# Image transformer layers with windowed, routed and banded attention and expert routing

A Trainium2 kernel in raw Bass, and a series of changes to it. Each change is traced through the code, then its result is given.

The kernel runs 1024 image tokens, in `T = 8` tiles of 128, through several attention layers and expert layers, with one program per engine and named semaphores between the programs. In the second attention, `n1`, the vector engine writes the indices of the chosen blocks to `topi`. For each tile the pool's `split_stacks` copies `KV = 4` key blocks from `kst` into `kfil` and four value blocks from `vaug` into `vfil`, both with two slots, and then writes the masked queries `qr`. The tensor engine takes scores, transposes and value products in one loop of lagged steps, while the vector and scalar engines evacuate PSUM. Order rests on semaphore counts: `n1_qm` rises once per tile, `n1_s` eight times and `n1_pv` twice.

## The inputs

The reference program's inputs, by name, type and shape:

~~~text
x: float32 [1, 32, 32, 128]
L0_conv_qkv_w: float32 [384, 128]
L0_conv_qkv_b: float32 [384]
L0_conv_proj_w: float32 [128, 128]
L0_conv_proj_b: float32 [128]
L0_conv_rpb: float32 [8, 13, 13]
L1_conv_wq_proj: float32 [128, 128]
L1_conv_bq_proj: float32 [128]
L1_conv_wk_proj: float32 [128, 128]
L1_conv_bk_proj: float32 [128]
L1_conv_wv_proj: float32 [128, 128]
L1_conv_bv_proj: float32 [128]
L1_conv_wq_a: float32 [128, 128]
L1_conv_bq_a: float32 [128]
L1_conv_wk_a: float32 [128, 128]
L1_conv_bk_a: float32 [128]
L1_conv_wv_a: float32 [128, 128]
L1_conv_bv_a: float32 [128]
L1_conv_wo_a: float32 [128, 128]
L1_conv_bo_a: float32 [128]
L1_conv_conv_w: float32 [5, 5, 128, 128]
L1_conv_conv_b: float32 [128]
L1_conv_ln1_g: float32 [128]
L1_conv_ln1_b: float32 [128]
L1_conv_ln2_g: float32 [128]
L1_conv_ln2_b: float32 [128]
L2_attn_Wqkv: float32 [128, 384]
L2_attn_Wproj: float32 [128, 128]
L2_attn_bproj: float32 [128]
L2_ffn_Wr: float32 [128, 8]
L2_ffn_br: float32 [8]
L2_ffn_ln_g: float32 [8, 128]
L2_ffn_ln_b: float32 [8, 128]
L2_ffn_W1: float32 [8, 128, 512]
L2_ffn_b1: float32 [8, 512]
L2_ffn_W2: float32 [8, 512, 128]
L2_ffn_b2: float32 [8, 128]
L3_attn_W_q: float32 [128, 64]
L3_attn_W_k: float32 [128, 64]
L3_attn_W_v: float32 [128, 64]
L3_attn_W_o: float32 [64, 128]
L3_attn_b_o: float32 [128]
L3_ffn_gate_w: float32 [128, 8]
L3_ffn_gate_b: float32 [8]
L3_ffn_w1: float32 [8, 128, 512]
L3_ffn_b1: float32 [8, 512]
L3_ffn_w2: float32 [8, 512, 128]
L3_ffn_b2: float32 [8, 128]
~~~

## The kernel

This version passes the check below. Parts that the changes do not touch are left out, as marked.

~~~python
from contextlib import ExitStack
import concourse.bass as bass
from concourse import mybir
P = 128
IMG = 32
T = IMG * IMG // P
N = T * P
HALF = 512
F32 = mybir.dt.float32
F32R = mybir.dt.float32r
U32 = mybir.dt.uint32
U8 = mybir.dt.uint8
ALU = mybir.AluOpType
ACT = mybir.ActivationFunctionType
AX = mybir.AxisListType
NEG = -1.0e30
FMAX = 3.4028234e38
NH8, HD8 = 8, 16
NH4, HD4 = 4, 32
KW = 7
REL = 2 * KW - 1
ROWS = P // IMG
LR = 3 * ROWS
KV = 4
HEADS = T * NH8
N0_EXP, N0_T, N0_V = 8, 12, 14
N1_EXP, N1_T, N1_V = 2, 5, 7
O_COPY, O_TURN, O_NORM, O_BACK, O_TURNED, O_PROJECT, O_ADD = 8, 9, 10, 11, 12, 13, 14
N0_ACT, N1_ACT = 4, 2
RADIUS = 32
U = 64
E = 8
FH = 512
FC = FH // P
CAP = 160
VEC = {}
# ... lines 37 to 41 left out
NVEC = sum(c for _, c in VEC.values())
ROWVEC = ["L0_conv_v_b", "L1_conv_bv_a", "L1_conv_bo_a", "L1_conv_ln1_g", "L1_conv_ln1_b", "L1_conv_ln2_g",
          "L1_conv_ln2_b", "L2_attn_bproj", "L3_attn_b_o"]
NROW = len(ROWVEC) * P + 2 * E
KINDS = {
# ... lines 47 to 89 left out
PLACE = {name: (kind, sum(c for _, c in names[:i])) for kind, names in KINDS.items() for i, (name, _) in enumerate(names)}
class Chain:
    def __init__(self, eng, sem):
        self.eng, self.sem, self.n = eng, sem, 0
    def __call__(self, ins):
        self.n += 1
        ins.then_inc(self.sem, 1)
        self.eng.wait_ge(self.sem, self.n)
def build(nc, A, out):
    with ExitStack() as ctx:
        def sb(name, shape, dt=F32):
            return ctx.enter_context(nc.sbuf_tensor(name, shape, dt))
        sems = {}
        def S(name):
            name = PLACE.get(name, (name, 0))[0]
            if name not in sems:
                sems[name] = ctx.enter_context(nc.semaphore(name))
            return sems[name]
        def at(name, k):
            return S(name), PLACE.get(name, (name, 0))[1] + k
        ps = ctx.enter_context(nc.psum_tensor("ps", [P, 8, HALF], F32))
# ... lines 111 to 159 left out
        VW = NH8 * (HD8 + 1) + 15
# ... lines 161 to 201 left out
        def row(name):
            k = ROWVEC.index(name) * P
            return rows[:, k:k + P]
        def col(name, i=0):
            k = VEC[name][0] + i
            return vcols[:, k:k + 1]
        def halves(t):
            return t[:, 0:HALF], t[:, HALF:N]
        def n0_lo(t):
            return max(t - 1, 0)
        def n0_hi(t):
            return min(t + 2, T)
        def n0_w(m):
            return P * (n0_hi(m // NH8) - n0_lo(m // NH8))
        def arena_s(t):
            return arena[:, 3072 * (t % 3):3072 * (t % 3) + 3072].rearrange("p (h k) -> p h k", h=NH8)
        def hid(e):
            return arena[:, 4096 * (e % 2):4096 * (e % 2) + 4096].rearrange("p (c n) -> p c n", c=FC)
        def by_act(m, every):
            return m % every == every - 1
        def copied(eng, name, m, every):
            if by_act(m, every):
                eng.wait_ge(*at(f"{name}_pta", (m + 1) // every))
            else:
                eng.wait_ge(*at(f"{name}_ptd", m + 1 - (m + 1) // every))
# ... lines 227 to 252 left out
        def _(pool):
            link = Chain(pool, S("pool_chain"))
            def select(ap, pattern, base, mult, op=ALU.is_ge, fill=0.0):
                return pool.affine_select(out=ap, in_=ap, pattern=pattern, base=base, channel_multiplier=mult,
                                          compare_op=op, fill=fill)
# ... lines 258 to 275 left out
            link(pool.memset(rmask[:, :, :], NEG))
            for r in range(ROWS):
                link(pool.memset(rmask[32 * r:32 * r + 32, 0, r + 1:r + 1 + KW], 0.0))
            link(pool.memset(rmask[:, 1, ROWS:ROWS + KW], 0.0))
            pool.memset(rmask[:, 2, 1:1 + KW], 0.0).then_inc(S("rmask_ready"), 1)
            pool.wait_ge(*at("rmask_ready", 1))
            def root(i, src, dst, n):
                pool.wait_ge(*at("var_ready", i + 1))
                pool.tensor_tensor(dst, src, nhalf[:, 0:n], ALU.pow).then_inc(S("root_ready"), 1)
                pool.wait_ge(*at("root_ready", i + 1))
            link(pool.memset(neglo[:, :], 0.0))
            for q in (1, 3):
                link(pool.memset(neglo[32 * q:32 * q + 32, 0:1], -1.0))
            pool.memset(neglo[64:128, 1:2], -1.0).then_inc(S("neglo_ready"), 1)
            pool.wait_ge(*at("neglo_ready", 1))
            def round_parts(name):
                for u in range(16):
                    pool.wait_ge(*at(f"{name}_xq" if u % 2 else f"{name}_xk", u // 2 + 1))
                    pool.tensor_copy(pT[:, 4 + u % 4, :].bitcast(F32R), pT[:, u % 4, :]).then_inc(S(f"{name}_xh"), 1)
                    pool.wait_ge(*at(f"{name}_xh", u + 1))
            root(0, gv[:, :], grs[:, :], 1)
            link(pool.memset(mask2[:, :], 1.0))
            for q in range(4):
                m = mask2[32 * q:32 * q + 32, :]
                link(select(m, [[-HD8, 2]], 0, 1))
                link(select(m, [[HD8, 2]], HD8 - 1, -1))
            link(pool.memset(mask4[:, :], 1.0))
            link(select(mask4[:, :], [[-HD4, NH4]], 0, 1))
            link(select(mask4[:, :], [[HD4, NH4]], HD4 - 1, -1))
            pool.memset(vaug[:, :, :], 1.0).then_inc(S("ones_cols"), 1)
            pool.wait_ge(*at("ones_cols", 1))
            def small_consts():
                link(pool.memset(ones[:, :], 1.0))
                link(pool.memset(upper[:, :], 1.0))
                link(select(upper[:, :], [[1, P]], 0, -1))
                link(pool.memset(band[:, :], 0.0))
                link(select(band[:, :], [[-1, P]], 0, 1, ALU.is_ge, NEG))
                link(select(band[:, :], [[1, P]], RADIUS, -1, ALU.is_ge, NEG))
                link(pool.memset(tril8[:, :, :], 1.0))
                link(select(tril8[:, :, :], [[1, E], [-1, E]], -1, 0))
                for i, v in enumerate((0.0, 10000.0, -10000.0)):
                    link(pool.memset(fills[:, i, :], v))
            def split_stacks(name):
                for t in range(T):
                    if t == 0:
                        pool.wait_ge(*at(f"{name}_st", 16))
                    if t >= 2:
                        pool.wait_ge(*at(f"{name}_s", NH8 * (t - 1)))
                    if name == "n1":
                        for j in range(KV):
                            r = pool.value_load(topi[t:t + 1, j:j + 1], min_val=0, max_val=T - 1)
                            pool.tensor_copy(kfil[:, t % 2, :, P * j:P * j + P],
                                             kst[:, :, bass.ds(r * P, P)]).then_inc(S("k_gathered"), 1)
                            pool.wait_ge(*at("k_gathered", KV * t + j + 1))
                            if t >= 2:
                                pool.wait_ge(*at("n1_pv", 2 * (t - 1)))
                            pool.tensor_copy(vfil[:, t % 2, j, :],
                                             vaug[:, bass.ds(r, 1), :]).then_inc(S("v_gathered"), 1)
                            pool.wait_ge(*at("v_gathered", KV * t + j + 1))
                    pool.tensor_tensor(qr[:, t % 2, :, :].rearrange("p (g a) n -> p g a n", a=2),
                                       qst[:, :, P * t:P * t + P].unsqueeze(2).broadcast_to([P, 4, 2, P]),
                                       mask2[:, :].unsqueeze(1).unsqueeze(3).broadcast_to([P, 4, 2, P]),
                                       ALU.mult).then_inc(S(f"{name}_qm"), 1)
                    pool.wait_ge(*at(f"{name}_qm", t + 1))
            def split_heads(name, src, mask, nh, scores, tiles=T):
                for t in range(tiles):
                    if t == 0:
                        for i in (0, 1):
                            pool.wait_ge(*at(f"{name}_q", i + 1))
                    if t >= 2:
                        pool.wait_ge(*at(scores, nh * (t - 1)))
                    pool.tensor_tensor(qm[:, t % 2, 0:nh, :],
                                       src[:, P * t:P * t + P].unsqueeze(1).broadcast_to([P, nh, P]),
                                       mask[:, :].unsqueeze(2).broadcast_to([P, nh, P]),
                                       ALU.mult).then_inc(S(f"{name}_qm"), 1)
                    pool.wait_ge(*at(f"{name}_qm", t + 1))
            round_parts("n0")
            small_consts()
            split_stacks("n0")
            pool.wait_ge(*at("n0_sr", HEADS))
            pool.memset(kvpad[:, :, :], 0.0).then_inc(S("kvpad_zero"), 1)
            pool.memset(vaug1[:, :, U:U + 1], 1.0).then_inc(S("ones_cols"), 1)
            root(1, gv[:, :], grs[:, :], 1)
            pool.wait_ge(*at("l1_kp", 2))
            pool.wait_ge(*at("l1_vp", 2))
            pool.wait_ge(*at("kvpad_zero", 1))
            for i in range(2):
                pool.tensor_tensor(kvpad[:, 2 + 16 * i:18 + 16 * i, 2:2 + IMG],
                                   halves(bT)[i].rearrange("p (r w) -> p r w", w=IMG),
                                   halves(cT)[i].rearrange("p (r w) -> p r w", w=IMG),
                                   ALU.add).then_inc(S("kvpad_ready"), 1)
            round_parts("n1")
            pool.wait_ge(*at("topi_ready", 1))
            pool.wait_ge(*at("l1_v", 2))
            pool.wait_ge(*at("conv_ps", 2))
            split_stacks("n1")
            pool.memset(vaug4[:, :, :, HD4:HD4 + 1], 1.0).then_inc(S("ones_cols"), 1)
            pool.wait_ge(*at("ones_cols", 3))
            root(2, ve[:, :], rstd[:, :], T)
            root(3, ve[:, :], rstd[:, :], T)
            root(4, ve[:, :], rstd[:, :], T)
            for t in range(0, T, 4):
                v = aK[:, t:t + 4, :]
                pool.wait_ge(*at("na_norm", t + 4))
                pool.tensor_tensor(v, v, row("L2_attn_bproj").unsqueeze(1).broadcast_to([P, 4, P]),
                                   ALU.add).then_inc(S("xb2_ready"), 1)
            split_heads("n2", aT, mask4, NH4, "n2_s")
            root(5, ve[:, :], rstd[:, :], T)
            root(6, ve[:, :], rstd[:, :], T)
            for e in range(E):
                dst = (bT, cT)[e % 2]
                if e == 0:
# ... lines 388 to 390 left out
                pool.tensor_scalar(dst[:, :], nT[:, :], col("L2_ffn_ln_g", e), col("L2_ffn_ln_b", e),
                                   ALU.mult, ALU.add).then_inc(S("m2_xe"), 1)
            root(7, ve[:, :], rstd[:, :], T)
            for t in range(0, T, 4):
                v = aK[:, t:t + 4, :]
                pool.wait_ge(*at("nc_norm", t + 4))
                link(pool.tensor_tensor(v, v, row("L3_attn_b_o").unsqueeze(1).broadcast_to([P, 4, P]), ALU.add))
                pool.tensor_tensor(v, v, bK[:, t:t + 4, :], ALU.add).then_inc(S("xb3_ready"), 1)
            root(8, ve[:, :], rstd[:, :], T)
        @block.scalar
        def _(act):
            def evac2(dst, banks, ready, done, bias=None):
                for i in range(2):
                    act.wait_ge(*at(ready, i + 1))
                    if bias is None:
                        ins = act.activation(halves(dst)[i], ps[:, banks[i], :], ACT.Copy)
                    else:
                        ins = act.activation(halves(dst)[i], ps[:, banks[i], :], ACT.Identity, bias=bias)
                    ins.then_inc(S(done), 1)
            def stack_keys(name):
                for k in range(8):
                    u = 2 * k
                    act.wait_ge(*at(f"{name}_st_ps", u + 1))
                    if u >= 4:
                        act.wait_ge(*at(f"{name}_st", u - 3))
                    act.activation(pT[:, u % 4, :], ps[:, u % 4, :], ACT.Identity,
                                   bias=col(f"{name}_k_b", k // 2)).then_inc(S(f"{name}_xk"), 1)
            act.wait_ge(*at("first_in", 16))
            stack_keys("n0")
            def evac_pT(name, m, w):
                act.wait_ge(*at(f"{name}_pt", m + 1))
                if m >= 8:
                    act.wait_ge(*at(f"{name}_pv", (m - 8) // 4 + 1))
                act.activation(pT[:, m % 8, 0:w], ps[:, 4 + m % 2, 0:w], ACT.Copy).then_inc(S(f"{name}_pta"), 1)
            def o_copy(name, t, bank, rows=P):
                act.wait_ge(*at(f"{name}_ot", t + 1))
                act.activation(oT[0:rows, P * t:P * t + P], ps[0:rows, bank, 0:P], ACT.Copy).then_inc(S(f"{name}_oT"), 1)
            def output_steps(name, s):
                t, r = divmod(s - O_COPY, NH8)
                if r == 0 and 0 <= t < T:
                    act.wait_ge(*at(f"{name}_pv", 2 * t + 2))
                    act.activation(vsb[:, :, :], ps[:, 6 + t % 2, 0:2 * P].rearrange("p (a n) -> p a n", a=2),
                                   ACT.Copy).then_inc(S(f"{name}_vc"), 1)
                t, r = divmod(s - O_TURNED, NH8)
                if r == 0 and 0 <= t < T:
                    o_copy(name, t, 6 + t % 2)
# ... lines 437 to 496 left out
            for s in range(T + 4):
# ... lines 498 to 504 left out
                if 0 <= t < T:
                    act.wait_ge(*at("n3_pt", 2 * t + 2))
                    if t >= 2:
                        act.wait_ge(*at("n3_pv", t - 1))
                    act.activation(pT[:, 2 * (t % 2) + 1, :], ps[:, 3, :], ACT.Copy).then_inc(S("n3_pta"), 1)
                if s >= 4:
                    o_copy("n3", s - 4, 4 + (s - 4) % 2, U)
# ... lines 512 to 514 left out
        def _(pe):
            def mm(dst, lhsT, rhs, start=True, stop=True):
                return pe.matmul(dst, lhsT, rhs, start=start, stop=stop, skip_group_check=True)
            def turn4(bank, srcs, cols=P, rows=P):
                for j, src in enumerate(srcs):
                    ins = pe.transpose(ps[0:rows, bank, cols * j:cols * j + cols], src, ident[0:cols, 0:cols])
                return ins
            def product(ready, banks, w, src, rows=P):
                for i in range(2):
                    mm(ps[0:rows, banks[i], :], w, halves(src)[i]).then_inc(S(ready), 1)
            def values(ready, banks, src, w, n):
                for t in range(T):
                    ins = mm(ps[:, banks[t // 4], n * (t % 4):n * (t % 4) + n], src[:, P * t:P * t + P], w)
                    if t % 4 == 3:
                        ins.then_inc(S(ready), 1)
            def tokens_to_channels(ready, banks, src, norm):
                for i in range(2):
                    pe.wait_ge(*at(norm, 4 * i + 4))
                    turn4(banks[i], [src[:, 4 * i + j, :] for j in range(4)]).then_inc(S(ready), 1)
            def bias_columns(part):
                if part == 0:
                    pe.wait_ge(*at("shift_ready", 1))
                    pe.wait_ge(*at("rpb_in", 16))
                if part:
                    pe.wait_ge(*at("tab_ready", 3))
                for jj in range(16):
                    for r in range(ROWS):
                        ins = mm(ps[32 * r:32 * r + 32, 4 + jj // 4, 128 * (jj % 4):128 * (jj % 4) + NH8 * LR],
                                 shift[:, 16 * part + jj, :], rpbT[:, :, 3 - r:3 - r + LR])
                ins.then_inc(S("bias_ps"), 1)
            bias_columns(0)
            def group_average(i, bank):
                if i == 0:
                    pe.wait_ge(*at("gavg_ready", 1))
                pe.wait_ge(*at("gn_stats", i + 1))
                mm(ps[:, bank, 0:2], gavg[:, :], ge[:, :]).then_inc(S("gn_avg"), 1)
# ... lines 551 to 554 left out
            def stack_products(name, k_src, k_w, q_src, q_w):
                for u in range(16):
                    w, src = (q_w, q_src) if u % 2 else (k_w, k_src)
                    g, i = divmod(u // 2, 2)
                    if u >= 4:
                        pe.wait_ge(*at(f"{name}_xq" if u % 2 else f"{name}_xk", (u - 4) // 2 + 1))
                    for q in range(4):
                        ins = mm(ps[32 * q:32 * q + 32, u % 4, :], w[:, 32 * g:32 * g + 32], halves(src)[i])
                    ins.then_inc(S(f"{name}_st_ps"), 1)
# ... lines 564 to 570 left out
            pe.wait_ge(*at("tab_ready", 6))
            pe.wait_ge(*at("ones_cols", 1))
            def attention(name, scores, s_free, t_lag, v_lag, srcs, values_of, every, project):
                for s in range(HEADS + v_lag + 17):
# ... lines 575 to 577 left out
                        for i in range(2):
                            ins = pe.transpose(ps[:, 6 + t % 2, P * i:P * i + P], vsb[:, i, :], ident[:, :])
                        ins.then_inc(S(f"{name}_vt"), 1)
                    t, r = divmod(s - v_lag - O_PROJECT, NH8)
                    if r == 0 and 0 <= t < T:
                        pe.wait_ge(*at(f"{name}_oT", t + 1))
                        project(t, ps[:, 6 + t % 2, 0:P]).then_inc(S(f"{name}_proj"), 1)
                    t, r = divmod(s - v_lag - O_BACK, NH8)
                    if r == 0 and 0 <= t < T:
                        pe.wait_ge(*at(f"{name}_o", t + 1))
                        pe.transpose(ps[:, 6 + t % 2, 0:P], oK[:, t % 2, :], ident[:, :]).then_inc(S(f"{name}_ot"), 1)
                    if s < HEADS:
                        t, h = divmod(s, NH8)
                        if h == 0:
                            pe.wait_ge(*at(f"{name}_qm", t + 1))
                        if s >= 4:
                            pe.wait_ge(*at(s_free, s - 3))
                        scores(t, h, ps[:, s % 4, :]).then_inc(S(f"{name}_s"), 1)
                    m = s - t_lag
                    if 0 <= m < HEADS:
                        pe.wait_ge(*at(f"{name}_p", m + 1))
                        if m >= 2:
                            copied(pe, name, m - 2, every)
                        turn4(4 + m % 2, srcs(m)).then_inc(S(f"{name}_pt"), 1)
                    m = s - v_lag
                    if 0 <= m < HEADS and m % 4 == 3:
                        t, h = divmod(m - 3, NH8)
                        for i in range(4):
                            copied(pe, name, m - 3 + i, every)
                        if h == 0 and t >= 2:
                            pe.wait_ge(*at(f"{name}_add", t - 1))
                        vs = values_of(t)
                        for j, v in enumerate(vs):
                            for i in range(4):
                                k = (HD8 + 1) * (h + i)
                                ins = mm(ps[32 * i:32 * i + 32, 6 + t % 2, P * (h // 4):P * (h // 4) + P], v[:, k:k + 32],
                                         pT[:, (m - 3 + i) % 8, P * j:P * j + P], start=j == 0, stop=j == len(vs) - 1)
                        ins.then_inc(S(f"{name}_pv"), 1)
            def n0_scores(t, h, bank):
                return mm(bank[:, 0:P * (n0_hi(t) - n0_lo(t))], qr[:, t % 2, h, :], kr[:, h // 2, P * n0_lo(t):P * n0_hi(t)])
            attention("n0", n0_scores, "n0_sr", N0_T, N0_V,
                      lambda m: [arena_s(m // NH8)[:, m % NH8, P * j:P * j + P] for j in range(n0_w(m) // P)],
                      lambda t: [vaug[:, k, :] for k in range(n0_lo(t), n0_hi(t))], N0_ACT,
                      lambda t, bank: mm(bank, w0[:, 3, :], oT[:, P * t:P * t + P]))
            group_average(1, 2)
            pe.wait_ge(*at("w1_in", 16))
            pe.wait_ge(*at("g1_norm", 2))
# ... lines 625 to 644 left out
            for i in range(2):
# ... lines 646 to 649 left out
                ins.then_inc(S("conv_ps"), 1)
            pe.wait_ge(*at("topi_ready", 1))
            for i in range(2):
                pe.wait_ge(*at("gT_ready", i + 1))
# ... lines 654 to 657 left out
            def n1_scores(t, h, bank):
                return mm(bank, qr[:, t % 2, h, :], kfil[:, t % 2, h // 2, :])
# ... lines 660 to 671 left out
            for s in range(T + 5):
# ... lines 673 to 700 left out
                if 0 <= t < T:
# ... lines 702 to 704 left out
                    mm(ps[:, 7, 0:P], oT[:, P * t:P * t + P], w2p[:, :]).then_inc(S("n2_proj"), 1)
            def router(pre, k, bank, src):
                for t in range(T):
                    ins = mm(ps[:, bank, E * t:E * t + E], src[:, P * t:P * t + P], rout[:, k, :])
                ins.then_inc(S(f"{pre}_lg_ps"), 1)
# ... lines 710 to 757 left out
            def m2_w(e, second):
                pe.wait_ge(*at("fw_in", 32))
# ... lines 760 to 814 left out
            def m3_w(e, second):
                pe.wait_ge(*at("fv_in", 2 * 16 * E))
            experts("m3", lambda e: nT, lambda e: None, m3_w)
        @block.vector
        def _(dve):
            link = Chain(dve, S("dve_chain"))
            normed = [0]
            def group_norm(i, bank, norm):
# ... lines 823 to 836 left out
                for k in range(2):
                    dve.tensor_scalar(halves(nT)[k], halves(xT)[k], gm[:, 0:1], grs[:, :],
                                      ALU.subtract, ALU.mult).then_inc(S(norm), 1)
            def token_stats(src, norm):
                for t in range(T):
                    dve.bn_stats(st[:, t, :], src[:, t, :]).then_inc(S(norm + "_st"), 1)
                for t in range(T):
                    dve.wait_ge(*at(norm + "_st", t + 1))
                    dve.bn_aggr(mv[:, t, :], st[:, t, :]).then_inc(S(norm + "_mv"), 1)
                dve.wait_ge(*at(norm + "_mv", T))
                dve.tensor_scalar(ve[:, :], mv[:, :, 1], 1e-5, None, ALU.add).then_inc(S("var_ready"), 1)
            def root_of_variance():
                normed[0] += 1
                dve.wait_ge(*at("root_ready", normed[0]))
            def layer_norm(src, dst, norm):
                token_stats(src, norm)
                root_of_variance()
                for t in range(T):
                    dve.tensor_scalar(dst[:, t, :], src[:, t, :], mv[:, t, 0:1], rstd[:, t:t + 1],
                                      ALU.subtract, ALU.mult).then_inc(S(norm), 1)
            dve.wait_ge(*at("x_in", 16))
            group_norm(0, 3, "g0_norm")
            dve.wait_ge(*at("rmask_ready", 1))
            def bias_tables(part):
                dve.wait_ge(*at("bias_ps", part + 1))
                x = ps[:, 4:8, :].rearrange("p b (q c) -> p (b q) c", c=128)[:, :, 0:NH8 * LR]
                x = x.rearrange("p j (h l) -> p h l j", l=LR)
                for k, (tab, l0, l1) in enumerate(((tab_i, 0, LR), (tab_t, ROWS, LR), (tab_b, 0, 8))):
                    for h in range(0, NH8, 4):
                        ins = dve.tensor_tensor(
                            tab[:, h:h + 4, :, 16 * part:16 * part + 16], x[:, h:h + 4, l0:l1, :],
                            rmask[:, k, l0:l1].unsqueeze(1).unsqueeze(3).broadcast_to([P, 4, l1 - l0, 16]), ALU.add)
                    ins.then_inc(S("tab_ready"), 1)
            bias_tables(0)
            def stack_queries(name):
                for u in range(16 + 3):
                    if u < 16 and u % 2:
# ... lines 874 to 876 left out
                        dve.tensor_scalar(pT[:, u % 4, :], ps[:, u % 4, :], col(f"{name}_q_b", u // 4), HD8 ** -0.5,
                                          ALU.add, ALU.mult).then_inc(S(f"{name}_xq"), 1)
                    v = u - 3
                    if v >= 0:
                        g, i = divmod(v // 2, 2)
                        dst = qst if v % 2 else kr if name == "n0" else kst
                        dve.wait_ge(*at(f"{name}_xh", v + 1))
                        dve.scalar_tensor_tensor(dst[:, g, HALF * i:HALF * i + HALF], pT[:, 4 + v % 4, :],
                                                 neglo[:, 1 - v % 2:2 - v % 2], pT[:, v % 4, :],
                                                 ALU.mult, ALU.add).then_inc(S(f"{name}_st"), 1)
            dve.wait_ge(*at("first_in", 16))
            dve.wait_ge(*at("neglo_ready", 1))
            stack_queries("n0")
            def evac_values(ready, done, banks, dst, bias=None):
                for i in range(2):
                    dve.wait_ge(*at(ready, i + 1))
                    d = dst(i)
                    w = d.shape[1] * d.shape[2] * d.shape[3]
                    src = ps[:, banks[i], 0:w].rearrange("p (t h d) -> p t h d", t=4, h=d.shape[2])
                    if bias is None:
                        ins = dve.tensor_copy(d, src)
                    else:
                        ins = dve.tensor_tensor(d, src, bias.rearrange("p (h d) -> p h d", d=HD8).unsqueeze(1)
                                                .broadcast_to(list(d.shape)), ALU.add)
                    ins.then_inc(S(done), 1)
            dve.wait_ge(*at("row_in", 16))
            def vaug_heads(i):
                v = vaug[:, 4 * i:4 * i + 4, 0:NH8 * (HD8 + 1)]
                return v.rearrange("p t (h d) -> p t h d", h=NH8)[:, :, :, 0:HD8]
            dve.wait_ge(*at("ones_cols", 1))
            evac_values("n0_v_ps", "n0_v", (0, 1), vaug_heads, row("L0_conv_v_b"))
            bias_tables(1)
            def evac_pT(name, m, w):
                dve.wait_ge(*at(f"{name}_pt", m + 1))
                if m >= 8:
                    dve.wait_ge(*at(f"{name}_pv", (m - 8) // 4 + 1))
                dve.tensor_copy(pT[:, m % 8, 0:w], ps[:, 4 + m % 2, 0:w]).then_inc(S(f"{name}_ptd"), 1)
            def normalise(name, t, bank, nh, hd, step=None):
                step = step or hd + 1
                o = ps[:, bank, 0:nh * step].rearrange("p (h d) -> p h d", h=nh)
                if t >= 2:
                    dve.wait_ge(*at(f"{name}_ot", t - 1))
                link(dve.reciprocal(rs[:, t % 2, 0:nh], o[:, :, hd]))
                dve.tensor_tensor(oK[:, t % 2, 0:nh * hd].rearrange("p (h d) -> p h d", h=nh), o[:, :, 0:hd],
                                  rs[:, t % 2, 0:nh].unsqueeze(2).broadcast_to([P, nh, hd]),
                                  ALU.mult).then_inc(S(f"{name}_o"), 1)
            dve.wait_ge(*at("tab_ready", 6))
            for s in range(HEADS + N0_V + 17):
                t, r = divmod(s - N0_V - O_ADD, NH8)
                if r == 0 and 0 <= t < T:
                    dve.wait_ge(*at("n0_proj", t + 1))
                    v = xT[:, P * t:P * t + P]
                    dve.scalar_tensor_tensor(v, ps[:, 6 + t % 2, 0:P], col("L0_conv_proj_b"), v,
                                             ALU.add, ALU.add).then_inc(S("n0_add"), 1)
                t, r = divmod(s - N0_V - O_NORM, NH8)
                if r == 0 and 0 <= t < T:
                    dve.wait_ge(*at("n0_vt", t + 1))
                    normalise("n0", t, 6 + t % 2, NH8, HD8, 32)
                if s < HEADS:
# ... lines 936 to 943 left out
                    dve.tensor_tensor_reduce(arena_s(t)[:, h, 0:w], ps[:, s % 4, 0:w],
                                             tab[:, h, :, :].rearrange("p l j -> p (l j)"), 1.0, -FMAX,
                                             ALU.add, ALU.max, mx[:, t % 2, h:h + 1]).then_inc(S("n0_sr"), 1)
                    if h == NH8 - 1:
                        dve.wait_ge(*at("n0_sr", s + 1))
                        dve.tensor_scalar(nmx[:, t, :], mx[:, t % 2, :], -1.0, None, ALU.mult).then_inc(S("n0_nmx"), 1)
                m = s - N0_T
                if 0 <= m < HEADS and not by_act(m, N0_ACT):
# ... lines 952 to 954 left out
            for i in range(2):
                dve.wait_ge(*at("l1_kp_ps", i + 1))
                dve.tensor_scalar(halves(bT)[i], ps[:, 2 + i, :], col("L1_conv_bk_proj"), None, ALU.add).then_inc(S("l1_kp"), 1)
            dve.wait_ge(*at("l1_qp", 2))
            dve.wait_ge(*at("l1_kp", 2))
            for i, src in enumerate((aT, bT)):
                dve.tensor_reduce(loc[:, i, :], src[:, :].rearrange("p (t n) -> p t n", t=T), AX.X,
                                  ALU.add).then_inc(S("loc_sum"), 1)
            dve.wait_ge(*at("loc_sum", 2))
            dve.tensor_scalar(loc[:, :, :], loc[:, :, :], 1.0 / P, None, ALU.mult).then_inc(S("loc_ready"), 1)
            stack_queries("n1")
            evac_values("l1_v_ps", "l1_v", (0, 1), vaug_heads, row("L1_conv_bv_a"))
            dve.wait_ge(*at("sloc_ps", 1))
            link(dve.tensor_copy(sloc[:, :], ps[0:T, 6, 0:T]))
            link(dve.max(top8[:, :], sloc[:, :]))
            dve.max_index(topi[:, :], top8[:, :], sloc[:, :]).then_inc(S("topi_ready"), 1)
            for ready, done, bank, dst, bias in (("x1t_ps", "x1_tok", 0, aK, "L1_conv_ln2_b"),
                                                 ("n1t_ps", "n1_tok", 2, bK, "L1_conv_bo_a"),
                                                 ("gt_ps", "g_tok", 6, cK, "L1_conv_ln1_b")):
                for i in range(2):
                    dve.wait_ge(*at(ready, i + 1))
                    dve.tensor_tensor(dst[:, 4 * i:4 * i + 4, :], ps[:, bank + i, :].rearrange("p (t c) -> p t c", t=4),
                                      row(bias).unsqueeze(1).broadcast_to([P, 4, P]), ALU.add).then_inc(S(done), 1)
            for s in range(HEADS + N1_V + 17):
                t, r = divmod(s - N1_V - O_ADD, NH8)
                if r == 0 and 0 <= t < T:
                    dve.wait_ge(*at("n1_proj", t + 1))
                    dve.tensor_tensor(bK[:, t, :], ps[:, 6 + t % 2, 0:P], bK[:, t, :], ALU.add).then_inc(S("n1_add"), 1)
                t, r = divmod(s - N1_V - O_NORM, NH8)
                if r == 0 and 0 <= t < T:
                    dve.wait_ge(*at("n1_vt", t + 1))
                    normalise("n1", t, 6 + t % 2, NH8, HD8, 32)
                if s < HEADS and s % 2 == 1:
                    dve.wait_ge(*at("n1_s", s + 1))
                    k = s // 2
                    if k >= 16:
                        dve.wait_ge(*at("n1_p", 2 * (k - 15)))
                    b = (s - 1) % 4
                    dve.tensor_reduce(nmx[:, k % 16, 0:2], ps[:, b:b + 2, :], AX.X, ALU.max,
                                      negate=True).then_inc(S("n1_nmx"), 1)
# ... lines 995 to 997 left out
            dve.wait_ge(*at("n1_add", T))
            def gained_norm(src, row_name, plus, dst, norm):
                token_stats(src, norm)
                for t in range(T):
                    dve.scalar_tensor_tensor(src[:, t, :], src[:, t, :], mv[:, t, 0:1], row(row_name),
                                             ALU.subtract, ALU.mult).then_inc(S(norm + "_gain"), 1)
                root_of_variance()
                for t in range(T):
                    dve.wait_ge(*at(norm + "_gain", t + 1))
                    dve.scalar_tensor_tensor(dst[:, t, :], src[:, t, :], rstd[:, t:t + 1], plus[:, t, :],
                                             ALU.mult, ALU.add).then_inc(S(norm), 1)
            gained_norm(bK, "L1_conv_ln1_g", cK, cK, "ln1_norm")
            dve.wait_ge(*at("ln1_norm", T))
            gained_norm(cK, "L1_conv_ln2_g", aK, aK, "ln2_norm")
            dve.wait_ge(*at("ln2_norm", T))
            layer_norm(aK, bK, "na_norm")
            for i in range(2):
                dve.wait_ge(*at("n2_q_ps", i + 1))
                dve.tensor_scalar(halves(aT)[i], ps[:, 2 + i, :], HD4 ** -0.5, None, ALU.mult).then_inc(S("n2_q"), 1)
            dve.wait_ge(*at("ones_cols", 3))
            evac_values("n2_v_ps", "n2_v", (6, 7), lambda i: vaug4[:, 4 * i:4 * i + 4, :, 0:HD4])
            dve.wait_ge(*at("xb2_ready", 2))
            for s in range(T + 5):
                if s < T:
                    dve.wait_ge(*at("n2_s", NH4 * (s + 1)))
                    if s >= 4:
                        dve.wait_ge(*at("n2_pt", s - 3))
                    v = pS[:, s % 4, :].rearrange("p (h k) -> p h k", h=NH4)
                    dve.tensor_tensor(v, ps[:, s % 2, :].rearrange("p (h k) -> p h k", h=NH4),
                                      band[:, :].unsqueeze(1).broadcast_to([P, NH4, P]), ALU.add).then_inc(S("n2_sr"), 1)
                    dve.wait_ge(*at("n2_sr", s + 1))
                    dve.tensor_reduce(nmx[:, s, 0:NH4], v, AX.X, ALU.max, negate=True).then_inc(S("n2_nmx"), 1)
                t = s - 1
                if 0 <= t < T:
                    dve.wait_ge(*at("n2_pt", t + 1))
                    if t >= 4:
                        dve.wait_ge(*at("n2_pv", t - 3))
                    dve.tensor_copy(pT[:, t % 4, :], ps[:, 2 + t % 2, :]).then_inc(S("n2_ptd"), 1)
                t = s - 2
                if 0 <= t < T:
# ... lines 1038 to 1040 left out
                if 0 <= t < T:
                    dve.wait_ge(*at("n2_proj", t + 1))
                    dve.tensor_tensor(aK[:, t, :], ps[:, 7, 0:P], aK[:, t, :], ALU.add).then_inc(S("n2_add"), 1)
            dve.wait_ge(*at("n2_add", T))
            def over_experts(v):
                return v.unsqueeze(2).broadcast_to([P, T, E])
# ... lines 1047 to 1063 left out
            def accumulate(pre, acc):
                for e in range(E):
                    for t in range(T):
                        if t % 4 == 0:
                            dve.wait_ge(*at(f"{pre}_fc2", 2 * e + t // 4 + 1))
                        if e:
                            dve.wait_ge(*at(f"{pre}_acc", T * (e - 1) + t + 1))
                        dve.scalar_tensor_tensor(acc[:, t, :], ps[:, 4 + 2 * (e % 2) + t // 4, P * (t % 4):P * (t % 4) + P],
                                                 cw[:, t, e:e + 1], acc[:, t, :],
                                                 ALU.mult, ALU.add).then_inc(S(f"{pre}_acc"), 1)
            layer_norm(aK, bK, "nb_norm")
            dve.wait_ge(*at("nb_norm", T))
# ... lines 1076 to 1080 left out
            link(dve.reciprocal(rsm[:, :], sm[:, :]))
            dve.tensor_tensor(cw[:, :, :], ex[:, :, :], over_experts(rsm[:, :]), ALU.mult).then_inc(S("m2_cw"), 1)
            for i in range(2):
                dve.wait_ge(*at("m2_b2_ps", i + 1))
                v = aK[:, 4 * i:4 * i + 4, :]
                dve.tensor_tensor(v, ps[:, 6 + i, :].rearrange("p (t c) -> p t c", t=4), v, ALU.add).then_inc(S("m2_b2"), 1)
            dve.wait_ge(*at("m2_b2", 2))
            accumulate("m2", aK)
            dve.wait_ge(*at("m2_acc", T * E))
            layer_norm(aK, bK, "nc_norm")
            for i in range(2):
                dve.wait_ge(*at("n3_q_ps", i + 1))
                dve.tensor_scalar(aT[0:U, HALF * i:HALF * i + HALF], ps[0:U, 2 + i, :], U ** -0.5, None,
                                  ALU.mult).then_inc(S("n3_q"), 1)
            evac_values("n3_v_ps", "n3_v", (6, 7), lambda i: vaug1[:, 4 * i:4 * i + 4, 0:U].unsqueeze(2))
            dve.wait_ge(*at("xb3_ready", 2))
            for s in range(T + 5):
# ... lines 1098 to 1101 left out
                if 0 <= t < T:
                    dve.wait_ge(*at("n3_pt", 2 * t + 1))
                    if t >= 2:
                        dve.wait_ge(*at("n3_pv", t - 1))
                    dve.tensor_copy(pT[:, 2 * (t % 2), :], ps[:, 2, :]).then_inc(S("n3_ptd"), 1)
                t = s - 2
                if 0 <= t < T:
# ... lines 1109 to 1111 left out
                if 0 <= t < T:
                    dve.wait_ge(*at("n3_proj", t + 1))
                    dve.tensor_tensor(aK[:, t, :], ps[:, 6 + t % 2, 0:P], aK[:, t, :], ALU.add).then_inc(S("n3_add"), 1)
            dve.wait_ge(*at("n3_add", T))
            layer_norm(aK, bK, "nd_norm")
# ... lines 1117 to 1125 left out
            dve.scalar_tensor_tensor(cw[:, :, :], ps[:, 3, 0:T * E].rearrange("p (t e) -> p t e", e=E), float(CAP) + 0.5,
                                     ex[:, :, :], ALU.is_lt, ALU.mult).then_inc(S("m3_cw"), 1)
            dve.wait_ge(*at("m3_cw", 1))
            dve.engine_nop().then_inc(S("m3_pos_read"), 1)
# ... lines 1130 to 1135 left out
            for t in range(T):
# ... lines 1137 to 1143 left out
                link(dve.copy_predicated(y, nanm[:, t, :], fills[:, 2, :]))
                dve.tensor_tensor(aK[:, t, :], aK[:, t, :], y, ALU.add).then_inc(S("y_ready"), 1)
def kernel(**inputs):
    import numpy as _np
# ... lines 1148 to 1150 left out
    def experts_first(w):
        return w.transpose(1, 0, 2)
    def experts_second(w):
        return w.reshape(E, FC, P, P).transpose(2, 0, 1, 3)
    def stacked(b):
        return _np.tile(b.reshape(4, 32), (1, 4)).reshape(4 * P)
# ... lines 1157 to 1178 left out
    for name, v in laid.items():
        v = _np.ascontiguousarray(v)
        arrays[f"in_{name}_dram"] = v
        args[name] = nc.dram_tensor(f"in_{name}_dram", v.shape, mybir.dt.from_np(v.dtype), kind="ExternalInput").ap()
    out = nc.dram_tensor("out_0_dram", (1, IMG, IMG, P), F32, kind="ExternalOutput").ap()
# ... lines 1184 to 1187 left out
~~~

## The check

Each version is built for the chip and then run in the instruction-level simulator with its race detector on. The run must end, and the outputs must be finite and agree with the reference within bounds. A version can fail by a data race (a PSUM bank conflict among them), a semaphore race, a deadlock, NaN or inf, wrong values, a read of memory that it has not written, or a refusal by the build. The simulator fills memory that was never written with NaN and refuses most reads of bytes that still belong to an earlier tile.

## Change 1, to the kernel above

~~~diff
--- before.py
+++ after.py
@@ -321,17 +321,6 @@
                         pool.wait_ge(*at(f"{name}_st", 16))
                     if t >= 2:
                         pool.wait_ge(*at(f"{name}_s", NH8 * (t - 1)))
-                    if name == "n1":
-                        for j in range(KV):
-                            r = pool.value_load(topi[t:t + 1, j:j + 1], min_val=0, max_val=T - 1)
-                            pool.tensor_copy(kfil[:, t % 2, :, P * j:P * j + P],
-                                             kst[:, :, bass.ds(r * P, P)]).then_inc(S("k_gathered"), 1)
-                            pool.wait_ge(*at("k_gathered", KV * t + j + 1))
-                            if t >= 2:
-                                pool.wait_ge(*at("n1_pv", 2 * (t - 1)))
-                            pool.tensor_copy(vfil[:, t % 2, j, :],
-                                             vaug[:, bass.ds(r, 1), :]).then_inc(S("v_gathered"), 1)
-                            pool.wait_ge(*at("v_gathered", KV * t + j + 1))
                     pool.tensor_tensor(qr[:, t % 2, :, :].rearrange("p (g a) n -> p g a n", a=2),
                                        qst[:, :, P * t:P * t + P].unsqueeze(2).broadcast_to([P, 4, 2, P]),
                                        mask2[:, :].unsqueeze(1).unsqueeze(3).broadcast_to([P, 4, 2, P]),
@@ -369,6 +358,7 @@
             pool.wait_ge(*at("l1_v", 2))
             pool.wait_ge(*at("conv_ps", 2))
             split_stacks("n1")
+            pool.wait_ge(*at("k_gathered", KV * T))
             pool.memset(vaug4[:, :, :, HD4:HD4 + 1], 1.0).then_inc(S("ones_cols"), 1)
             pool.wait_ge(*at("ones_cols", 3))
             root(2, ve[:, :], rstd[:, :], T)
@@ -606,6 +596,8 @@
                             copied(pe, name, m - 3 + i, every)
                         if h == 0 and t >= 2:
                             pe.wait_ge(*at(f"{name}_add", t - 1))
+                        if h == 0 and name == "n1":
+                            pe.wait_ge(*at("v_gathered", KV * (t + 1)))
                         vs = values_of(t)
                         for j, v in enumerate(vs):
                             for i in range(4):
@@ -968,6 +960,7 @@
             link(dve.tensor_copy(sloc[:, :], ps[0:T, 6, 0:T]))
             link(dve.max(top8[:, :], sloc[:, :]))
             dve.max_index(topi[:, :], top8[:, :], sloc[:, :]).then_inc(S("topi_ready"), 1)
+            dve.wait_ge(*at("topi_ready", 1))
             for ready, done, bank, dst, bias in (("x1t_ps", "x1_tok", 0, aK, "L1_conv_ln2_b"),
                                                  ("n1t_ps", "n1_tok", 2, bK, "L1_conv_bo_a"),
                                                  ("gt_ps", "g_tok", 6, cK, "L1_conv_ln1_b")):
@@ -975,7 +968,18 @@
                     dve.wait_ge(*at(ready, i + 1))
                     dve.tensor_tensor(dst[:, 4 * i:4 * i + 4, :], ps[:, bank + i, :].rearrange("p (t c) -> p t c", t=4),
                                       row(bias).unsqueeze(1).broadcast_to([P, 4, P]), ALU.add).then_inc(S(done), 1)
+            def gather_keys(t, j):
+                if t >= 2:
+                    dve.wait_ge(*at("n1_s", NH8 * (t - 1)))
+                r = dve.value_load(topi[t:t + 1, j:j + 1], min_val=0, max_val=T - 1)
+                dve.tensor_copy(kfil[:, t % 2, :, P * j:P * j + P],
+                                kst[:, :, bass.ds(r * P, P)]).then_inc(S("k_gathered"), 1)
+            for j in range(KV):
+                gather_keys(0, j)
             for s in range(HEADS + N1_V + 17):
+                t, r = divmod(s + NH8 - 2, NH8)
+                if r < KV and 0 < t < T:
+                    gather_keys(t, r)
                 t, r = divmod(s - N1_V - O_ADD, NH8)
                 if r == 0 and 0 <= t < T:
                     dve.wait_ge(*at("n1_proj", t + 1))
~~~

The change moves the gather into kfil from the pool engine to a vector-engine gather_keys, takes the gather into vfil out of split_stacks, and adds a tensor-engine wait on v_gathered. Two things are to be checked: whether each n1_scores read of kfil is ordered after the gather_keys writes for its tile, and whether vfil is filled and v_gathered reaches KV * (t + 1) for every tile.

For `n1` the tensor engine's score at `s = 0` reads `kfil[:, 0, 0, :]`. The wait printed ahead of it is `pe.wait_ge(*at(f"{name}_qm", t + 1))`, with value 1; the wait on `s_free` stands under `if s >= 4`. The pool increments `n1_qm` with its product into `qr`. In the kernel above, that product stood behind the tile's four key gathers and so vouched for them. Now `gather_keys(0, j)` on the vector engine is the writer, issued after `topi_ready` and after three groups of token copies. The pool's product needs `topi_ready`, not `k_gathered`, and `pool.wait_ge(*at("k_gathered", KV * T))` stands after `split_stacks("n1")`. The score can therefore read `kfil` while `gather_keys(0, 0)` is writing it, a data race.

The diff also deletes the copy into `vfil` together with its `v_gathered` increments, yet makes the tensor engine wait for `KV * (t + 1)`, 4 for tile 0. With a lag of `N1_V = 7` that wait is reached at `s = 10`. It is a second fault, a wait that is never met, but the unordered read at `s = 0` comes first.

Verdict: it fails with a data race.

Result: the version failed with a data race.

~~~text
RaceCondition: Single-core race (core 0)
READ(kr) without proper synchronization with prior op WRITE(kr) which is DVE instruction #307, but this READ is only synchronized with DVE instructions through #306.
Prior Instruction I-5504 : DVE TensorCopy out=[dt.float32r@kr_set:[[4096, 128], [512, 4], [1, 128]]] in=[dt.float32@arena_set:R[DVE_tmp_5511][[9216, 128], [1024, 4], [1, 128]]]  update:S[k_gathered]++1
Current Instruction I-2604 :  PE Matmult wait:S[queries_split]>=9 out=[dt.float32@ps_set:[[4096, 128], [1, 512]]] in=[dt.float32r@kr_set:[[4096, 128], [1, 512]], dt.float32r@qr_set:[[2048, 128], [1, 128]]] start_tensor_calc=True stop_tensor_calc=True tile_size=(128, 128) tile_position=(0, 0)  update:S[scores_ps]++1
~~~

## Change 2, to the kernel above

~~~diff
--- before.py
+++ after.py
@@ -288,6 +288,8 @@
                 link(pool.memset(neglo[32 * q:32 * q + 32, 0:1], -1.0))
             pool.memset(neglo[64:128, 1:2], -1.0).then_inc(S("neglo_ready"), 1)
             pool.wait_ge(*at("neglo_ready", 1))
+            def copy(dst, src):
+                return pool.tensor_scalar(dst, src, 1.0, 0.0, ALU.mult, ALU.add)
             def round_parts(name):
                 for u in range(16):
                     pool.wait_ge(*at(f"{name}_xq" if u % 2 else f"{name}_xk", u // 2 + 1))
@@ -369,6 +371,7 @@
             pool.wait_ge(*at("l1_v", 2))
             pool.wait_ge(*at("conv_ps", 2))
             split_stacks("n1")
+            pool.wait_ge(*at("k_gathered", KV * T))
             pool.memset(vaug4[:, :, :, HD4:HD4 + 1], 1.0).then_inc(S("ones_cols"), 1)
             pool.wait_ge(*at("ones_cols", 3))
             root(2, ve[:, :], rstd[:, :], T)
@@ -590,6 +593,8 @@
                         t, h = divmod(s, NH8)
                         if h == 0:
                             pe.wait_ge(*at(f"{name}_qm", t + 1))
+                            if name == "n1":
+                                pe.wait_ge(*at("k_gathered", KV * (t + 1)))
                         if s >= 4:
                             pe.wait_ge(*at(s_free, s - 3))
                         scores(t, h, ps[:, s % 4, :]).then_inc(S(f"{name}_s"), 1)
@@ -975,7 +980,18 @@
                     dve.wait_ge(*at(ready, i + 1))
                     dve.tensor_tensor(dst[:, 4 * i:4 * i + 4, :], ps[:, bank + i, :].rearrange("p (t c) -> p t c", t=4),
                                       row(bias).unsqueeze(1).broadcast_to([P, 4, P]), ALU.add).then_inc(S(done), 1)
+            def gather_keys(t, j):
+                if t >= 2:
+                    dve.wait_ge(*at("n1_s", NH8 * (t - 1)))
+                r = dve.value_load(topi[t:t + 1, j:j + 1], min_val=0, max_val=T - 1)
+                dve.tensor_copy(kfil[:, t % 2, :, P * j:P * j + P],
+                                kst[:, :, bass.ds(r * P, P)]).then_inc(S("k_gathered"), 1)
+            for j in range(KV):
+                gather_keys(0, j)
             for s in range(HEADS + N1_V + 17):
+                t, r = divmod(s + NH8 - 2, NH8)
+                if r < KV and 0 < t < T:
+                    gather_keys(t, r)
                 t, r = divmod(s - N1_V - O_ADD, NH8)
                 if r == 0 and 0 <= t < T:
                     dve.wait_ge(*at("n1_proj", t + 1))
~~~

The change adds a vector-engine gather_keys into kfil beside the pool's gather in split_stacks, with new pool and tensor-engine waits on k_gathered. Two things are to be checked: whether all writes to a kfil slot are ordered against each other and against n1_scores, and whether each k_gathered threshold is reached only by the gathers it stands for.

The pool still runs `pool.tensor_copy(kfil[:, t % 2, :, P * j:P * j + P],` in `split_stacks`, once `topi_ready`, `l1_v`, `conv_ps` and `n1_st` allow. The vector engine now runs `gather_keys(0, j)` into the same columns of slot 0. Its only wait stands under `if t >= 2`. The last waits ahead of the call are on `x1t_ps`, `n1t_ps` and `gt_ps`, which report tensor-engine results, not the pool's copy. After `topi_ready` neither engine waits for the other's copy, so the pool's write for `t = 0, j = 0` and the vector engine's write of the same bytes have no order. That is a data race. Both copy the same block; the race detector refuses the clash all the same.

Both engines also increment `k_gathered`, eight times per tile, while the pool waits for `KV * t + j + 1` and the tensor engine for `KV * (t + 1)`. A count of 4 may be two gathers from each engine. This second fault bears on waits that follow the first pair of writes, so the pair is met first.

Verdict: it fails with a data race.

Result: the version failed with a data race.

~~~text
RaceCondition: Single-core race (core 0)
WRITE(kr) without proper synchronization with prior op WRITE(kr) which is Pool instruction #99, but this WRITE is only synchronized with Pool instructions through #98.
Prior Instruction I-368 :  PL TensorCopy out=[dt.float32r@kr_set:[[4096, 128], [512, 4], [1, 128]]] in=[dt.float32@arena_set:R[Pool_tmp_375][[9216, 128], [1024, 4], [1, 128]]]  update:S[k_gathered]++1
Current Instruction I-6391 : DVE TensorCopy out=[dt.float32r@kr_set:[[4096, 128], [512, 4], [1, 128]]] in=[dt.float32@arena_set:R[DVE_tmp_6398][[9216, 128], [1024, 4], [1, 128]]]  update:S[k_gathered]++1
~~~

## Change 3, to the kernel above

~~~diff
--- before.py
+++ after.py
@@ -1014,7 +1014,6 @@
             for i in range(2):
                 dve.wait_ge(*at("n2_q_ps", i + 1))
                 dve.tensor_scalar(halves(aT)[i], ps[:, 2 + i, :], HD4 ** -0.5, None, ALU.mult).then_inc(S("n2_q"), 1)
-            dve.wait_ge(*at("ones_cols", 3))
             evac_values("n2_v_ps", "n2_v", (6, 7), lambda i: vaug4[:, 4 * i:4 * i + 4, :, 0:HD4])
             dve.wait_ge(*at("xb2_ready", 2))
             for s in range(T + 5):
~~~

The change removes the vector engine's wait on ones_cols before evac_values fills vaug4 with the n2 values. Two things are to be checked: whether the vector writes to vaug4 remain ordered after earlier uses of that memory, and whether the pool's memset of the ones column is complete before the tensor engine reads vaug4.

The removed line waited for `ones_cols` at 3. The pool increments it after `vaug`, after `vaug1` and, past `split_stacks("n1")`, with the memset of `vaug4[:, :, :, HD4:HD4 + 1]`. It then waits for 3 itself before it issues `root(2, ve[:, :], rstd[:, :], T)`, which brings `root_ready` to 3. On the vector engine `root_of_variance` adds one to `normed[0]` and waits for that count of `root_ready`. Two calls of `gained_norm` and `layer_norm(aK, bK, "na_norm")` stand ahead of `evac_values`, so `normed[0]` is at least 3 by then, whatever `group_norm` adds. That wait passes only after `root(2, ...)`. All that `ones_cols` at 3 stood for, the pool's gathers included, is therefore finished before the vector engine writes `vaug4`.

The memset fills column 32, and `evac_values` fills columns 0 to 31. Both `n2_v` increments come after `root_ready` at 3, hence after a memset whose completion the pool awaited. The tensor engine's lines are unchanged, and a read ordered behind `n2_v` finds the ones column complete.

Verdict: it passes the check.

Result: the version passed the check.

## Change 4, to the kernel above

~~~diff
--- before.py
+++ after.py
@@ -288,10 +288,12 @@
                 link(pool.memset(neglo[32 * q:32 * q + 32, 0:1], -1.0))
             pool.memset(neglo[64:128, 1:2], -1.0).then_inc(S("neglo_ready"), 1)
             pool.wait_ge(*at("neglo_ready", 1))
+            def copy(dst, src):
+                return pool.tensor_scalar(dst, src, 1.0, 0.0, ALU.mult, ALU.add)
             def round_parts(name):
                 for u in range(16):
                     pool.wait_ge(*at(f"{name}_xq" if u % 2 else f"{name}_xk", u // 2 + 1))
-                    pool.tensor_copy(pT[:, 4 + u % 4, :].bitcast(F32R), pT[:, u % 4, :]).then_inc(S(f"{name}_xh"), 1)
+                    copy(pT[:, 4 + u % 4, :].bitcast(F32R), pT[:, u % 4, :]).then_inc(S(f"{name}_xh"), 1)
                     pool.wait_ge(*at(f"{name}_xh", u + 1))
             root(0, gv[:, :], grs[:, :], 1)
             link(pool.memset(mask2[:, :], 1.0))
@@ -321,22 +323,20 @@
                         pool.wait_ge(*at(f"{name}_st", 16))
                     if t >= 2:
                         pool.wait_ge(*at(f"{name}_s", NH8 * (t - 1)))
-                    if name == "n1":
-                        for j in range(KV):
-                            r = pool.value_load(topi[t:t + 1, j:j + 1], min_val=0, max_val=T - 1)
-                            pool.tensor_copy(kfil[:, t % 2, :, P * j:P * j + P],
-                                             kst[:, :, bass.ds(r * P, P)]).then_inc(S("k_gathered"), 1)
-                            pool.wait_ge(*at("k_gathered", KV * t + j + 1))
-                            if t >= 2:
-                                pool.wait_ge(*at("n1_pv", 2 * (t - 1)))
-                            pool.tensor_copy(vfil[:, t % 2, j, :],
-                                             vaug[:, bass.ds(r, 1), :]).then_inc(S("v_gathered"), 1)
-                            pool.wait_ge(*at("v_gathered", KV * t + j + 1))
                     pool.tensor_tensor(qr[:, t % 2, :, :].rearrange("p (g a) n -> p g a n", a=2),
                                        qst[:, :, P * t:P * t + P].unsqueeze(2).broadcast_to([P, 4, 2, P]),
                                        mask2[:, :].unsqueeze(1).unsqueeze(3).broadcast_to([P, 4, 2, P]),
                                        ALU.mult).then_inc(S(f"{name}_qm"), 1)
                     pool.wait_ge(*at(f"{name}_qm", t + 1))
+                    if name == "n1":
+                        if t >= 2:
+                            pool.wait_ge(*at("n1_pv", 2 * (t - 1)))
+                        for j in range(KV):
+                            r = pool.value_load(topi[t:t + 1, j:j + 1], min_val=0, max_val=T - 1)
+                            pool.tensor_tensor(vfil[:, t % 2, j:j + 1, :], vaug[:, bass.ds(r, 1), :],
+                                               ones[:, 0:1].unsqueeze(2).broadcast_to([P, 1, VW]),
+                                               ALU.mult).then_inc(S("v_gathered"), 1)
+                            pool.wait_ge(*at("v_gathered", KV * t + j + 1))
             def split_heads(name, src, mask, nh, scores, tiles=T):
                 for t in range(tiles):
                     if t == 0:
@@ -369,6 +369,7 @@
             pool.wait_ge(*at("l1_v", 2))
             pool.wait_ge(*at("conv_ps", 2))
             split_stacks("n1")
+            pool.wait_ge(*at("k_gathered", KV * T))
             pool.memset(vaug4[:, :, :, HD4:HD4 + 1], 1.0).then_inc(S("ones_cols"), 1)
             pool.wait_ge(*at("ones_cols", 3))
             root(2, ve[:, :], rstd[:, :], T)
@@ -590,6 +591,8 @@
                         t, h = divmod(s, NH8)
                         if h == 0:
                             pe.wait_ge(*at(f"{name}_qm", t + 1))
+                            if name == "n1":
+                                pe.wait_ge(*at("k_gathered", KV * (t + 1)))
                         if s >= 4:
                             pe.wait_ge(*at(s_free, s - 3))
                         scores(t, h, ps[:, s % 4, :]).then_inc(S(f"{name}_s"), 1)
@@ -606,6 +609,8 @@
                             copied(pe, name, m - 3 + i, every)
                         if h == 0 and t >= 2:
                             pe.wait_ge(*at(f"{name}_add", t - 1))
+                        if h == 0 and name == "n1":
+                            pe.wait_ge(*at("v_gathered", KV * (t + 1)))
                         vs = values_of(t)
                         for j, v in enumerate(vs):
                             for i in range(4):
@@ -968,6 +973,7 @@
             link(dve.tensor_copy(sloc[:, :], ps[0:T, 6, 0:T]))
             link(dve.max(top8[:, :], sloc[:, :]))
             dve.max_index(topi[:, :], top8[:, :], sloc[:, :]).then_inc(S("topi_ready"), 1)
+            dve.wait_ge(*at("topi_ready", 1))
             for ready, done, bank, dst, bias in (("x1t_ps", "x1_tok", 0, aK, "L1_conv_ln2_b"),
                                                  ("n1t_ps", "n1_tok", 2, bK, "L1_conv_bo_a"),
                                                  ("gt_ps", "g_tok", 6, cK, "L1_conv_ln1_b")):
@@ -975,7 +981,18 @@
                     dve.wait_ge(*at(ready, i + 1))
                     dve.tensor_tensor(dst[:, 4 * i:4 * i + 4, :], ps[:, bank + i, :].rearrange("p (t c) -> p t c", t=4),
                                       row(bias).unsqueeze(1).broadcast_to([P, 4, P]), ALU.add).then_inc(S(done), 1)
+            def gather_keys(t, j):
+                if t >= 2:
+                    dve.wait_ge(*at("n1_s", NH8 * (t - 1)))
+                r = dve.value_load(topi[t:t + 1, j:j + 1], min_val=0, max_val=T - 1)
+                dve.tensor_copy(kfil[:, t % 2, :, P * j:P * j + P],
+                                kst[:, :, bass.ds(r * P, P)]).then_inc(S("k_gathered"), 1)
+            for j in range(KV):
+                gather_keys(0, j)
             for s in range(HEADS + N1_V + 17):
+                t, r = divmod(s + NH8 - 2, NH8)
+                if r < KV and 0 < t < T:
+                    gather_keys(t, r)
                 t, r = divmod(s - N1_V - O_ADD, NH8)
                 if r == 0 and 0 <= t < T:
                     dve.wait_ge(*at("n1_proj", t + 1))
~~~

The change moves the gather into kfil to a vector-engine gather_keys, rewrites the pool's rounding copy and value gather as arithmetic, and adds waits on k_gathered, v_gathered and topi_ready. Two things are to be checked: whether the vector, pool and tensor engines can always satisfy each other's waits in program order, and whether each kfil and vfil slot is rewritten only after its last reader.

In turn `s = 8t` the tensor engine needs `n1_qm` at `t + 1` and `k_gathered` at `4(t + 1)`. The products of tile `t` begin in turn `8t + 10` and need `v_gathered` at `4(t + 1)`. `divmod(s + NH8 - 2, NH8)` places `gather_keys(t, r)` in the vector engine's turns `8t - 6` to `8t - 3`, with tile 0 ahead of the loop: 32 increments, the pool's final count. Its wait for `n1_s` at `8(t - 1)` is already met, since turn `8t - 7` waited for `8t - 6`. The pool's query product needs `n1_s` at `8(t - 1)`, and its value gathers need `n1_pv` at `2(t - 1)`, reached in turn `8t - 2`. Every new wait points to an earlier turn, so no circle closes.

Slot `t % 2` of `kfil` was last read by the eight scores of tile `t - 2`, which `8(t - 1)` includes. For `vfil`, two `n1_pv` increments per tile make `2(t - 1)` include tile `t - 2`. The Trainium skill's page "TensorE: Matmul & The Clock Gate" has matmuls complete in program order, so those counts cover every earlier read.

Verdict: it passes the check.

Result: the version passed the check.

## Change 5, on top of change 4

~~~diff
--- before.py
+++ after.py
@@ -591,8 +591,6 @@
                         t, h = divmod(s, NH8)
                         if h == 0:
                             pe.wait_ge(*at(f"{name}_qm", t + 1))
-                            if name == "n1":
-                                pe.wait_ge(*at("k_gathered", KV * (t + 1)))
                         if s >= 4:
                             pe.wait_ge(*at(s_free, s - 3))
                         scores(t, h, ps[:, s % 4, :]).then_inc(S(f"{name}_s"), 1)
~~~

The change removes the tensor engine's wait on k_gathered before the first n1 score of each tile. Two things are to be checked: whether n1_qm and the other waits ahead of n1_scores order its reads of kfil after the gather_keys writes, and whether gather_keys rewrites a kfil slot only after n1_s shows its scores done.

The tensor engine's first `n1` score reads `kfil[:, 0, 0, :]` at `s = 0`. The wait left in front of it is `pe.wait_ge(*at(f"{name}_qm", t + 1))` with value 1; the one on `s_free` needs `s >= 4`. The pool increments `n1_qm` with its product into `qr`, which it issues after `topi_ready`, `l1_v`, `conv_ps` and `n1_st`. None of these covers the key gather: the vector engine increments `topi_ready` at `max_index`, then makes three groups of token copies, and only then runs `gather_keys(0, j)`. So `n1_qm` can stand at 1 while `gather_keys(0, 0)` is still to write `kfil`. The pool's wait for `k_gathered` comes after all of `split_stacks("n1")` and holds back no query product. Score and gather touch the same columns of slot 0 with no order between them.

For rewriting, `gather_keys` waits for `n1_s` at `NH8 * (t - 1)` when `t >= 2`. Eight scores per tile make that count include tile `t - 2`, the last reader of slot `t % 2`, so that direction holds. The read of tile 0 is already a data race.

Verdict: it fails with a data race.

Result: the version failed with a data race.

~~~text
RaceCondition: Single-core race (core 0)
READ(kr) without proper synchronization with prior op WRITE(kr) which is DVE instruction #307, but this READ is only synchronized with DVE instructions through #306.
Prior Instruction I-6054 : DVE TensorCopy out=[dt.float32r@kr_set:[[4096, 128], [512, 4], [1, 128]]] in=[dt.float32@arena_set:R[DVE_tmp_6061][[9216, 128], [1024, 4], [1, 128]]]  update:S[k_gathered]++1
Current Instruction I-3154 :  PE Matmult wait:S[queries_split]>=9 out=[dt.float32@ps_set:[[4096, 128], [1, 512]]] in=[dt.float32r@kr_set:[[4096, 128], [1, 512]], dt.float32r@qr_set:[[2048, 128], [1, 128]]] start_tensor_calc=True stop_tensor_calc=True tile_size=(128, 128) tile_position=(0, 0)  update:S[scores_ps]++1
~~~

## Change 6, on top of change 4

~~~diff
--- before.py
+++ after.py
@@ -609,8 +609,6 @@
                             copied(pe, name, m - 3 + i, every)
                         if h == 0 and t >= 2:
                             pe.wait_ge(*at(f"{name}_add", t - 1))
-                        if h == 0 and name == "n1":
-                            pe.wait_ge(*at("v_gathered", KV * (t + 1)))
                         vs = values_of(t)
                         for j, v in enumerate(vs):
                             for i in range(4):
~~~

The change removes the tensor engine's wait on v_gathered before the n1 value products. Two things are to be checked: whether the pool rewrites a vfil slot only after n1_pv shows its earlier products done, and whether the waits that remain order the products of every tile t after the pool's writes of vfil for that tile.

Before the value gathers of tile `t`, the pool waits for `n1_pv` at `2 * (t - 1)` when `t >= 2`. The tensor engine increments it twice per tile, on the last product of each group of four heads. Tiles 0 to `t - 2` are therefore done before slot `t % 2` is rewritten, and this direction holds.

The pool writes `vfil` for tile `t` after its `n1_qm` increment for that tile, and awaits each gather before going on. The products of tile `t` begin in turn `8t + 10`. For `t` up to 6 the tensor engine has by then passed turn `8t + 8`, where it waits for `n1_qm` at `t + 2`, an increment issued behind tile `t`'s four awaited gathers. Tile 7 has no next tile: the last such wait, `n1_qm` at 8 in turn 56, precedes its gathers in the pool's order. In turn 66 the waits in the products' own block are `copied(pe, name, m - 3 + i, every)` for `pT` and `n1_add` at 6, for tile 5's residual; ahead of that block stand `n1_o`, `n1_p` and `copied(pe, name, m - 2, every)`. None names the pool's writes, so the products read `vfil` slot 1 while the gathers may still be filling it, a data race.

Verdict: it fails with a data race.

Result: the version failed with a data race.

~~~text
RaceCondition: Single-core race (core 0)
READ(tabs) without proper synchronization with prior op WRITE(tabs) which is Pool instruction #135, but this READ is only synchronized with Pool instructions through #134.
Prior Instruction I-872 :  PL TensorTensor out=[dt.float32@tabs_set+5724:[[7168, 128], [1, 151]]] in=[dt.float32@vaug_set:R[Pool_tmp_877][[1208, 128], [1, 151]], dt.float32@ones_set:[[128, 128], [1, 1], [0, 151]]] op=AluOpType.mult  update:S[v_gathered]++1
Current Instruction I-4000 :  PE Matmult wait:S[residual_added]>=14 out=[dt.float32@ps_set+3584:[[4096, 32], [1, 128]]] in=[dt.float32@pT_set:[[4096, 128], [1, 128]], dt.float32@tabs_set+5724:[[7168, 128], [1, 32]]] start_tensor_calc=True stop_tensor_calc=False tile_size=(128, 32) tile_position=(0, 0) 
~~~
